# Vector-engine order in the quantised FFN tail: dequantisation moved one item further behind the scale search

A Trainium2 kernel in raw Bass, reviewed for correctness before it was run.

## The reference

~~~python
import numpy as np
import jax
import jax.numpy as jnp
def _softmax(x, axis=-1):
    return jax.nn.softmax(x, axis=axis)
def _gelu(x):
    return jax.nn.gelu(x, approximate=True)
def _silu(x):
    return jax.nn.silu(x)
def _sigmoid(x):
    return jax.nn.sigmoid(x)
def _layernorm(x, axis=-1, eps=1e-05):
    m = jnp.mean(x, axis=axis, keepdims=True)
    v = jnp.var(x, axis=axis, keepdims=True)
    return (x - m) / jnp.sqrt(v + eps)
def _scatter_add(tgt, idx, src, axis=0):
    return tgt.at[idx].add(src)
def _segment_sum(src, seg, n):
    return jax.ops.segment_sum(src, seg, n)
kernel_name = 'mk_xattn_ffn_d2_seqx_r8_c4bdf8'
def setup_inputs(seed: int=0):
    np.random.seed(seed)
    _w = jnp.asarray
    def _rec_inputs():
        import jax
        import jax.numpy as jnp
        _rk = jax.random.key(seed)
        x = -0.0003929 + 0.9999 * jax.random.normal(jax.random.fold_in(_rk, 1), (16, 64, 512), jnp.float32)
        _lenS = 64 - jax.random.randint(jax.random.fold_in(_rk, 7), (16,), 0, max(1, 64 // 4) + 1, jnp.int32)
        _lenS2 = 64 - jax.random.randint(jax.random.fold_in(_rk, 8), (16,), 0, max(1, 64 // 4) + 1, jnp.int32)
        _ctx_4096P = jax.random.normal(jax.random.fold_in(_rk, 11), (16, 16, 512), jnp.float32)
        _ctx_4096c = jax.random.dirichlet(jax.random.fold_in(_rk, 511), 0.3 * jnp.ones((16,), jnp.float32), (16, 64))
        _ctx_4096t = jnp.einsum('bsk,bkd->bsd', _ctx_4096c, _ctx_4096P)
        _ctx_4096t = _ctx_4096t * jax.lax.rsqrt(jnp.mean(jnp.square(_ctx_4096t)) + 1e-12) * 0.953939
        ctx_4096 = 2.81802e-05 + 1.00001 * (_ctx_4096t + 0.3 * jax.random.normal(jax.random.fold_in(_rk, 611), (16, 64, 512), jnp.float32))
        _validS = jnp.arange(64)[None, :] < _lenS[:, None]
        _validS2 = jnp.arange(64)[None, :] < _lenS2[:, None]
        _causal = jnp.tril(jnp.ones((64, 64), dtype=bool))
        mask_BxSxS2_ff0 = jnp.where(jnp.ones((16, 64, 64), dtype=bool), 0.0, -1000000000.0).astype(jnp.float32)
        return (x, ctx_4096, mask_BxSxS2_ff0)
    x, ctx_4096, mask_BxSxS2_ff0 = _rec_inputs()
    def _L0_xattn_setup():
        import jax, jax.numpy as jnp
        import numpy as np
        BS, SEQ, D_MODEL = (4, 128, 512)
        N_Q_HEADS, N_KV_HEADS, D_K, D_V = (32, 8, 128, 128)
        ROPE_BASE = 10000.0
        def _rotate_half(x):
            x1, x2 = jnp.split(x, 2, axis=-1)
            return jnp.concatenate([-x2, x1], axis=-1)
        def _apply_rope(x, pos0):
            d = x.shape[-1]
            seq = x.shape[2]
            inv_freq = 1.0 / ROPE_BASE ** (jnp.arange(0, d, 2, dtype=jnp.float32) / d)
            pos = (pos0 + jnp.arange(seq)).astype(jnp.float32)
            ang = pos[:, None] * inv_freq[None, :]
            cos = jnp.concatenate([jnp.cos(ang), jnp.cos(ang)], axis=-1)
            sin = jnp.concatenate([jnp.sin(ang), jnp.sin(ang)], axis=-1)
            return x * cos[None, None] + _rotate_half(x) * sin[None, None]
        key = jax.random.key(seed)
        ks = jax.random.split(key, 8)
        w_scale = 0.02
        return {'query': jax.random.normal(ks[0], (BS, SEQ, D_MODEL), dtype=jnp.float32), 'key': jax.random.normal(ks[1], (BS, SEQ, D_MODEL), dtype=jnp.float32), 'value': jax.random.normal(ks[2], (BS, SEQ, D_MODEL), dtype=jnp.float32), 'mask': jnp.zeros((BS, SEQ, SEQ), dtype=jnp.float32), 'wq': jax.random.normal(ks[3], (D_MODEL, N_Q_HEADS * D_K), dtype=jnp.float32) * w_scale, 'wk': jax.random.normal(ks[4], (D_MODEL, N_KV_HEADS * D_K), dtype=jnp.float32) * w_scale, 'wv': jax.random.normal(ks[5], (D_MODEL, N_KV_HEADS * D_V), dtype=jnp.float32) * w_scale, 'wo': jax.random.normal(ks[6], (N_Q_HEADS * D_V, D_MODEL), dtype=jnp.float32) * w_scale, 'curr_seq_pos': 0}
    _L0_xattn_all = _L0_xattn_setup()
    _L0_xattn_in = {k: v for k, v in _L0_xattn_all.items() if k in ('wq', 'wk', 'wv', 'wo')}
    del _L0_xattn_all
    def _L0_ffn_setup():
        import jax, jax.numpy as jnp
        import numpy as np
        HIDDEN = 512
        INTER = 1376
        def _ternary_quantize(w):
            scale = jnp.mean(jnp.abs(w))
            return jnp.clip(jnp.round(w / scale), -1.0, 1.0) * scale
        key = jax.random.key(seed)
        kx, kg, ku, kd = jax.random.split(key, 4)
        x = jax.random.normal(kx, (2, 256, HIDDEN), dtype=jnp.float32)
        w_gate = _ternary_quantize(jax.random.normal(kg, (INTER, HIDDEN), dtype=jnp.float32) * 0.02)
        w_up = _ternary_quantize(jax.random.normal(ku, (INTER, HIDDEN), dtype=jnp.float32) * 0.02)
        w_down = _ternary_quantize(jax.random.normal(kd, (HIDDEN, INTER), dtype=jnp.float32) * 0.02)
        return {'x': x, 'w_gate': w_gate, 'w_up': w_up, 'w_down': w_down}
    _L0_ffn_all = _L0_ffn_setup()
    _L0_ffn_in = {k: v for k, v in _L0_ffn_all.items() if k in ('w_gate', 'w_up', 'w_down')}
    del _L0_ffn_all
    def _L1_xattn_setup():
        import jax, jax.numpy as jnp
        import numpy as np
        HEADS = 32
        KV_HEADS = 8
        HEAD_DIM = 128
        EPS = 1e-06
        def rms_norm(x, w):
            var = jnp.mean(jnp.square(x.astype(jnp.float32)), axis=-1, keepdims=True)
            return (x.astype(jnp.float32) * jax.lax.rsqrt(var + EPS)).astype(x.dtype) * w
        key = jax.random.key(seed)
        ks = jax.random.split(key, 6)
        bsz, n_lat, seq, hidden = (8, 64, 512, 512)
        return {'latents': jax.random.normal(ks[0], (bsz, n_lat, hidden), jnp.float32), 'context': jax.random.normal(ks[1], (bsz, seq, hidden), jnp.float32), 'Wq': jax.random.normal(ks[2], (hidden, HEADS * HEAD_DIM), jnp.float32) * 0.02, 'Wk': jax.random.normal(ks[3], (hidden, KV_HEADS * HEAD_DIM), jnp.float32) * 0.02, 'Wv': jax.random.normal(ks[4], (hidden, KV_HEADS * HEAD_DIM), jnp.float32) * 0.02, 'Wo': jax.random.normal(ks[5], (HEADS * HEAD_DIM, hidden), jnp.float32) * 0.02, 'q_norm_w': jnp.ones((HEAD_DIM,), jnp.float32), 'k_norm_w': jnp.ones((HEAD_DIM,), jnp.float32)}
    _L1_xattn_all = _L1_xattn_setup()
    _L1_xattn_in = {k: v for k, v in _L1_xattn_all.items() if k in ('Wq', 'Wk', 'Wv', 'Wo', 'q_norm_w', 'k_norm_w')}
    del _L1_xattn_all
    def _L1_ffn_setup():
        import jax, jax.numpy as jnp
        import numpy as np
        EPS = 1e-05
        QMAX = 127.0
        def _fake_quant_lastdim(x):
            s = jnp.max(jnp.abs(x), axis=-1, keepdims=True) / QMAX
            s = jnp.maximum(s, 1e-08)
            q = jnp.clip(jnp.round(x / s), -QMAX, QMAX) * s
            return q
        def _dyn_quant_linear(x, w, b):
            xq = _fake_quant_lastdim(x)
            wq = _fake_quant_lastdim(w)
            return jnp.einsum('bti,oi->bto', xq, wq) + b
        def _layernorm(x, gamma, beta):
            mu = jnp.mean(x, axis=-1, keepdims=True)
            var = jnp.mean(jnp.square(x - mu), axis=-1, keepdims=True)
            return (x - mu) * jax.lax.rsqrt(var + EPS) * gamma + beta
        key = jax.random.key(seed)
        k1, k2, k3, k4, k5 = jax.random.split(key, 5)
        B, T, INTER, LLM = (8, 32, 512, 512)
        return {'vit_embeds': jax.random.normal(k1, (B, T, INTER), jnp.float32), 'gamma': jnp.ones((INTER,), jnp.float32), 'beta': jnp.zeros((INTER,), jnp.float32), 'w1': jax.random.normal(k2, (LLM, INTER), jnp.float32) * 0.02, 'b1': jax.random.normal(k3, (LLM,), jnp.float32) * 0.02, 'w3': jax.random.normal(k4, (LLM, LLM), jnp.float32) * 0.02, 'b3': jax.random.normal(k5, (LLM,), jnp.float32) * 0.02}
    _L1_ffn_all = _L1_ffn_setup()
    _L1_ffn_in = {k: v for k, v in _L1_ffn_all.items() if k in ('gamma', 'beta', 'w1', 'b1', 'w3', 'b3')}
    del _L1_ffn_all
    return {'x': x, 'ctx_4096': ctx_4096, 'mask_BxSxS2_ff0': mask_BxSxS2_ff0, 'L0_xattn_wq': _L0_xattn_in['wq'], 'L0_xattn_wk': _L0_xattn_in['wk'], 'L0_xattn_wv': _L0_xattn_in['wv'], 'L0_xattn_wo': _L0_xattn_in['wo'], 'L0_ffn_w_gate': _L0_ffn_in['w_gate'], 'L0_ffn_w_up': _L0_ffn_in['w_up'], 'L0_ffn_w_down': _L0_ffn_in['w_down'], 'L1_xattn_Wq': _L1_xattn_in['Wq'], 'L1_xattn_Wk': _L1_xattn_in['Wk'], 'L1_xattn_Wv': _L1_xattn_in['Wv'], 'L1_xattn_Wo': _L1_xattn_in['Wo'], 'L1_xattn_q_norm_w': _L1_xattn_in['q_norm_w'], 'L1_xattn_k_norm_w': _L1_xattn_in['k_norm_w'], 'L1_ffn_gamma': _L1_ffn_in['gamma'], 'L1_ffn_beta': _L1_ffn_in['beta'], 'L1_ffn_w1': _L1_ffn_in['w1'], 'L1_ffn_b1': _L1_ffn_in['b1'], 'L1_ffn_w3': _L1_ffn_in['w3'], 'L1_ffn_b3': _L1_ffn_in['b3']}
def reference(x, ctx_4096, mask_BxSxS2_ff0, L0_xattn_wq, L0_xattn_wk, L0_xattn_wv, L0_xattn_wo, L0_ffn_w_gate, L0_ffn_w_up, L0_ffn_w_down, L1_xattn_Wq, L1_xattn_Wk, L1_xattn_Wv, L1_xattn_Wo, L1_xattn_q_norm_w, L1_xattn_k_norm_w, L1_ffn_gamma, L1_ffn_beta, L1_ffn_w1, L1_ffn_b1, L1_ffn_w3, L1_ffn_b3):
    import jax
    import jax.numpy as jnp
    def _L0_xattn_ref(query, key, value, mask, wq, wk, wv, wo, curr_seq_pos):
        import jax, jax.numpy as jnp
        import numpy as np
        BS, SEQ, D_MODEL = (4, 128, 512)
        N_Q_HEADS, N_KV_HEADS, D_K, D_V = (32, 8, 128, 128)
        ROPE_BASE = 10000.0
        def _rotate_half(x):
            x1, x2 = jnp.split(x, 2, axis=-1)
            return jnp.concatenate([-x2, x1], axis=-1)
        def _apply_rope(x, pos0):
            d = x.shape[-1]
            seq = x.shape[2]
            inv_freq = 1.0 / ROPE_BASE ** (jnp.arange(0, d, 2, dtype=jnp.float32) / d)
            pos = (pos0 + jnp.arange(seq)).astype(jnp.float32)
            ang = pos[:, None] * inv_freq[None, :]
            cos = jnp.concatenate([jnp.cos(ang), jnp.cos(ang)], axis=-1)
            sin = jnp.concatenate([jnp.sin(ang), jnp.sin(ang)], axis=-1)
            return x * cos[None, None] + _rotate_half(x) * sin[None, None]
        bs, sq, _ = query.shape
        n_groups = N_Q_HEADS // N_KV_HEADS
        q = (query @ wq).reshape(bs, sq, N_Q_HEADS, D_K).transpose((0, 2, 1, 3))
        sk = key.shape[1]
        k = (key @ wk).reshape(bs, sk, N_KV_HEADS, 1, D_K)
        k = jnp.repeat(k, n_groups, axis=3).reshape(bs, sk, N_Q_HEADS, D_K).transpose((0, 2, 1, 3))
        v = (value @ wv).reshape(bs, sk, N_KV_HEADS, 1, D_V)
        v = jnp.repeat(v, n_groups, axis=3).reshape(bs, sk, N_Q_HEADS, D_V).transpose((0, 2, 1, 3))
        scale = jnp.sqrt(jnp.float32(D_K))
        q = _apply_rope(q, curr_seq_pos)
        k = _apply_rope(k, curr_seq_pos)
        raw = jnp.einsum('bhqd,bhkd->bhqk', q, k) / scale
        masked = raw + mask[:bs, None, curr_seq_pos:curr_seq_pos + sq, :sk]
        attn = jax.nn.softmax(masked, axis=-1)
        out = jnp.einsum('bhqk,bhkd->bhqd', attn, v)
        out = out.transpose((0, 2, 1, 3)).reshape(bs, sq, N_Q_HEADS * D_V)
        return out @ wo
    def _L0_ffn_ref(x, w_gate, w_up, w_down):
        import jax, jax.numpy as jnp
        import numpy as np
        HIDDEN = 512
        INTER = 1376
        def _ternary_quantize(w):
            scale = jnp.mean(jnp.abs(w))
            return jnp.clip(jnp.round(w / scale), -1.0, 1.0) * scale
        xf = x.astype(jnp.float32) / 128.0
        gate = jnp.einsum('bsh,ih->bsi', xf, w_gate)
        up = jnp.einsum('bsh,ih->bsi', xf, w_up)
        inter = jax.nn.silu(gate) * up
        inter_q = jnp.trunc(jnp.clip(inter * 128.0, -128.0, 127.0)).astype(jnp.int8)
        down = jnp.einsum('bsi,hi->bsh', inter_q.astype(jnp.float32), w_down)
        out = jnp.trunc(jnp.clip(down * 128.0, -128.0, 127.0)).astype(jnp.int8)
        return out
    def _L1_xattn_ref(latents, context, Wq, Wk, Wv, Wo, q_norm_w, k_norm_w):
        import jax, jax.numpy as jnp
        import numpy as np
        HEADS = 32
        KV_HEADS = 8
        HEAD_DIM = 128
        EPS = 1e-06
        def rms_norm(x, w):
            var = jnp.mean(jnp.square(x.astype(jnp.float32)), axis=-1, keepdims=True)
            return (x.astype(jnp.float32) * jax.lax.rsqrt(var + EPS)).astype(x.dtype) * w
        bsz, q_len, hidden = latents.shape
        kv = jnp.concatenate([context, latents], axis=1)
        kv_len = kv.shape[1]
        groups = HEADS // KV_HEADS
        q = (latents @ Wq).reshape(bsz, q_len, HEADS, HEAD_DIM).transpose(0, 2, 1, 3)
        k = (kv @ Wk).reshape(bsz, kv_len, KV_HEADS, HEAD_DIM).transpose(0, 2, 1, 3)
        v = (kv @ Wv).reshape(bsz, kv_len, KV_HEADS, HEAD_DIM).transpose(0, 2, 1, 3)
        q = rms_norm(q, q_norm_w)
        k = rms_norm(k, k_norm_w)
        qg = q.reshape(bsz, KV_HEADS, groups, q_len, HEAD_DIM)
        scale = 1.0 / np.sqrt(HEAD_DIM)
        scores = jnp.einsum('bhgqd,bhkd->bhgqk', qg, k) * scale
        probs = jax.nn.softmax(scores.astype(jnp.float32), axis=-1).astype(q.dtype)
        out = jnp.einsum('bhgqk,bhkd->bhgqd', probs, v)
        out = out.reshape(bsz, HEADS, q_len, HEAD_DIM).transpose(0, 2, 1, 3)
        out = out.reshape(bsz, q_len, HEADS * HEAD_DIM)
        return out @ Wo
    def _L1_ffn_ref(vit_embeds, gamma, beta, w1, b1, w3, b3):
        import jax, jax.numpy as jnp
        import numpy as np
        EPS = 1e-05
        QMAX = 127.0
        def _fake_quant_lastdim(x):
            s = jnp.max(jnp.abs(x), axis=-1, keepdims=True) / QMAX
            s = jnp.maximum(s, 1e-08)
            q = jnp.clip(jnp.round(x / s), -QMAX, QMAX) * s
            return q
        def _dyn_quant_linear(x, w, b):
            xq = _fake_quant_lastdim(x)
            wq = _fake_quant_lastdim(w)
            return jnp.einsum('bti,oi->bto', xq, wq) + b
        def _layernorm(x, gamma, beta):
            mu = jnp.mean(x, axis=-1, keepdims=True)
            var = jnp.mean(jnp.square(x - mu), axis=-1, keepdims=True)
            return (x - mu) * jax.lax.rsqrt(var + EPS) * gamma + beta
        h = _layernorm(vit_embeds, gamma, beta)
        h = _dyn_quant_linear(h, w1, b1)
        h = jax.nn.gelu(h, approximate=False)
        h = _dyn_quant_linear(h, w3, b3)
        return h
    x = x + _L0_xattn_ref(_layernorm(x, axis=-1), ctx_4096, ctx_4096, mask_BxSxS2_ff0, L0_xattn_wq, L0_xattn_wk, L0_xattn_wv, L0_xattn_wo, 0)
    x = x + _L0_ffn_ref(_layernorm(x, axis=-1), L0_ffn_w_gate, L0_ffn_w_up, L0_ffn_w_down)
    x = x + _L1_xattn_ref(_layernorm(x, axis=-1), ctx_4096, L1_xattn_Wq, L1_xattn_Wk, L1_xattn_Wv, L1_xattn_Wo, L1_xattn_q_norm_w, L1_xattn_k_norm_w)
    x = x + _L1_ffn_ref(_layernorm(x, axis=-1), L1_ffn_gamma, L1_ffn_beta, L1_ffn_w1, L1_ffn_b1, L1_ffn_w3, L1_ffn_b3)
    return x
_drawn_inputs = setup_inputs
def setup_inputs(seed=0):
    import zlib
    import numpy as np
    out = dict(_drawn_inputs(seed))
    spreads = {'L1_xattn_q_norm_w': (1.0, 0.6),
     'L1_xattn_k_norm_w': (1.0, 0.6),
     'L1_ffn_gamma': (1.0, 0.6),
     'L1_ffn_beta': (0.0, 0.587)}
    factors = {'L0_xattn_wq': 2.836, 'L0_xattn_wk': 2.849, 'L1_ffn_b1': 8.0, 'L1_ffn_b3': 3.116}
    for name, (base, spread) in spreads.items():
        noise = np.random.default_rng([zlib.crc32(name.encode()), seed]).standard_normal(out[name].shape)
        drawn = base * np.exp(spread * noise) if base else spread * noise
        out[name] = jnp.asarray(drawn.astype(out[name].dtype))
    for name, factor in factors.items():
        out[name] = (out[name] * factor).astype(out[name].dtype)
    return out
~~~

## The kernel before

This version passed the check below.

Parts that the change does not touch are left out, as marked.

~~~python
from contextlib import ExitStack
import concourse.bass as bass
from concourse import mybir
F32 = mybir.dt.float32
F32R = mybir.dt.float32r
BF16 = mybir.dt.bfloat16
I32 = mybir.dt.int32
ACT = mybir.ActivationFunctionType
ALU = mybir.AluOpType
AX = mybir.AxisListType
P = 128
NB, S, DM = 16, 64, 512
TOK = NB * S
NT = TOK // P
KT = DM // P
HD = 128
NQ, NKV = 32, 8
GROUP = NQ // NKV
BANK = 512
HALF = TOK // BANK
NBH = NB // HALF
INTER = 1376
SM_SCALE = float(HD) ** -0.5
LN_EPS = 1e-5
RMS_EPS = 1e-6
ROUND = 1.5 * 2.0 ** 23
QMAX = 127.0
# ... lines 28 to 44 left out
def split_product(eng, out, terms, first=True, last=True):
    n = 0
    for lhs_hi, lhs_lo, rhs_hi, rhs_lo in terms:
        for a, b in ((lhs_hi, rhs_hi), (lhs_lo, rhs_hi), (lhs_hi, rhs_lo)):
            ins = eng.matmul(out, a, b, start=(first and n == 0), stop=(last and n == 3 * len(terms) - 1))
            n += 1
    return ins
# ... lines 52 to 59 left out
RAW_SLOTS = 4
C_K, C_V, C_Q, C_O = 0, 1, 2, 2 + GROUP
CHUNKS = 2 + 2 * GROUP
# ... lines 63 to 65 left out
class AttentionWeights:
    def __init__(self, nc, st, scope, tag, wq, wk, wv, wo):
        self.raw = scope.enter_context(nc.sbuf_tensor(f"{tag}_w_raw", [P, RAW_SLOTS, BANK], F32))
        self.hi, self.lo = (scope.enter_context(nc.sbuf_tensor(f"{tag}_w_{n}", [P, CHUNKS, BANK], F32R))
# ... lines 70 to 112 left out
def load_inputs(nc, st, x, q_norm, k_norm, rope_cos, rope_sin, rope_cos_rows, rope_sin_rows):
    with ExitStack() as ctx:
        norm_w = ctx.enter_context(nc.sbuf_tensor("norm_w", [P, 2], F32))
# ... lines 116 to 147 left out
RSQRT_SEED = float(0x5F3759DF)
RSQRT_STEPS = 10
# ... lines 150 to 158 left out
def norm_columns(nc, st, tag, weights, together=False, ctx_t=None):
    with ExitStack() as ctx:
        def sb(name, shape, dt=F32):
            return ctx.enter_context(nc.sbuf_tensor(f"{tag}_{name}", shape, dt))
# ... lines 163 to 165 left out
        cols = [ctx.enter_context(nc.psum_tensor(f"{tag}_cols{i}", [P, BANK], F32)) for i in range(4)]
# ... lines 167 to 247 left out
class QuantFfn:
    ITEMS = [(l, t) for l in range(2) for t in range(NT)]
    FLIPS = [("w", 0, k) for k in range(KT)] + [("x", n) for n in range(2)] + [("w", 1, k) for k in range(KT)] + [
        ("x", n) for n in range(2, 16)]
    RING = 4
    LATE = (13, 15)
    def __init__(self, nc, st, scope, tag, gamma, beta, w1, b1, w3, b3, out):
        def sb(name, shape, dt=F32):
            return scope.enter_context(nc.sbuf_tensor(f"{tag}_{name}", shape, dt))
# ... lines 257 to 263 left out
        def on_keys(name, shape, dt=F32):
            return scope.enter_context(nc.sbuf_tensor(f"{tag}_{name}", shape, dt, side="right"))
# ... lines 266 to 272 left out
        self.var, self.rstd, self.tmp, self.shift = (sb(n, [P, NT]) for n in ("var", "rstd", "tmp", "shift"))
        self.top, self.scale, self.inv = (sb(n, [P, len(self.ITEMS)]) for n in ("top", "scale", "inv"))
        self.rows_landed, self.out_landed = sem("rows_landed"), sem("out_landed")
        self.w_landed = [sem(f"w_landed{l}") for l in range(2)]
# ... lines 277 to 292 left out
    def store(self, eng):
        stored = [0, 0]
        for n in range(NT, 2 * NT):
            t, late = self.ITEMS[n][1], int(n in self.LATE)
            stored[late] += 1
            eng.wait_ge(self.summed[late], stored[late])
# ... lines 299 to 369 left out
    def find_scale(self, eng, chain, n):
        l, t = self.ITEMS[n]
        if l == 0 and t < 4:
            eng.wait_ge(self.offset, t + 1)
# ... lines 374 to 384 left out
    def round(self, eng, n):
        l, t = self.ITEMS[n]
        eng.wait_ge(self.inverted, n + 1)
        eng.activation(self.y[:, t], self.y[:, t], ACT.Copy, scale=self.inv[:, n:n + 1], bias=ROUND).then_inc(self.lined, 1)
    def turn(self, eng, n):
        l, t = self.ITEMS[n]
        flip = self.flip_of["x", n]
        eng.wait_ge(self.lined, n + 1)
# ... lines 393 to 404 left out
    def multiply(self, eng, n):
        l, t = self.ITEMS[n]
        job = self.job_of["x", n]
        eng.wait_ge(self.copied, max(self.flip_of["x", n], self.flip_of["w", l, KT - 1]) + 1)
# ... lines 409 to 412 left out
        last.then_inc(self.proj_full, 1)
    def dequant(self, eng, n):
        l, t = self.ITEMS[n]
        job = self.job_of["x", n]
        eng.wait_ge(self.proj_full, job + 1)
# ... lines 418 to 420 left out
    def bias(self, eng, n):
        l, t = self.ITEMS[n]
        eng.wait_ge(self.proj_drained, self.job_of["x", n] + 1)
        eng.tensor_tensor(self.y[:, t], self.y[:, t], self.rows["b1"][:], ALU.add).then_inc(self.biased, 1)
    def gelu(self, eng, n):
        l, t = self.ITEMS[n]
        eng.wait_ge(self.biased, t + 1)
        eng.activation(self.y[:, t], self.y[:, t], ACT.Gelu).then_inc(self.gelued, 1)
    def finish(self, eng, n):
        l, t = self.ITEMS[n]
        eng.wait_ge(self.proj_drained, self.job_of["x", n] + 1)
        eng.wait_ge(self.based, t + 1)
        eng.tensor_tensor(self.st.x[:, t], self.st.x[:, t], self.y[:, t], ALU.add)\
           .then_inc(self.summed[int(n in self.LATE)], 1)
def attention(nc, st, tag, rope, weights, mask=None, tail=None):
    KL = S if rope else 2 * S
    KVH = NBH * KL // (2 * P)
    TKH = NBH * KL // BANK
    SJ = TJ = TKH
    UNITS = 4 * NKV
# ... lines 441 to 456 left out
    def number(*what):
        proj_job[what] = len(proj_job)
        if what[0] in ("kv", "q"):
            turn_job[what] = len(turn_job)
    def number_att(*what):
        att_job[what] = len(att_job)
        if what[0] != "out":
            turned_by[what] = len(turned_by)
    for j in range(KVH):
        number("kv", 0, 0, j)
# ... lines 467 to 486 left out
    if tail:
        for n in range(len(tail.ITEMS)):
            if n == 2:
                number("row", 1)
# ... lines 491 to 495 left out
    with ExitStack() as ctx:
        def sb(name, shape, dt=F32):
            return ctx.enter_context(nc.sbuf_tensor(f"{tag}_{name}", shape, dt))
# ... lines 499 to 516 left out
        proj = [ctx.enter_context(nc.psum_tensor(f"{tag}_proj{i}", [P, BANK], F32)) for i in range(4)]
        sco = [ctx.enter_context(nc.psum_tensor(f"{tag}_sco{i}", [P, BANK], F32)) for i in range(2)]
        att = [ctx.enter_context(nc.psum_tensor(f"{tag}_att{i}", [P, BANK], F32)) for i in range(2)]
# ... lines 520 to 557 left out
        def _(eng):
            if rope:
                for g in range(2):
                    eng.dma_start(mask_sb[64 * g:64 * g + 64], mask.rearrange("b q k -> q b k")).then_inc(mask_landed, 16)
            for n in range(RAW_SLOTS, len(weights.turns)):
                weights.load(eng, n)
            if rope:
# ... lines 565 to 570 left out
        def _(eng):
# ... lines 572 to 750 left out
            project(g, 1, 1, 0)
            turn(u + 1)
            weigh(u + 1)
            eng.wait_ge(sco_drained, SJ * UNITS)
            tail.turn_weights(eng, 0)
            tail.spread_weight_row(eng, 0)
            project(g, 1, 0, 1)
            project(g, 1, 1, 1)
            for p in range(2):
                project(g, 1, 2, p)
            for p in range(2):
                project(g, 1, 3, p)
            tail.turn(eng, 0)
            tail.turn(eng, 1)
            tail.multiply(eng, 0)
            tail.multiply(eng, 1)
            tail.turn_weights(eng, 1)
            tail.spread_weight_row(eng, 1)
            tail.turn(eng, 2)
            tail.turn(eng, 3)
            for n in range(2, len(tail.ITEMS)):
                tail.multiply(eng, n)
                if n + 2 < len(tail.ITEMS):
                    tail.turn(eng, n + 2)
        @block.vector
        def _(eng):
            chain = Chain(eng, chained)
            def rope_k(g, h, j):
                what = "kv", g, h, j
                job, r, half = proj_job[what], turn_job[what], HD // 2
                bank = proj[job % 4][:].rearrange("p (b w d) -> p b w d", b=2, w=2)
                a, b = (t[:, r % 2, 0:2 * HD].rearrange("p (b d) -> p b d", b=2) for t in (turn_a, turn_b))
                eng.wait_ge(v_copied, KVH * (2 * g + h) + j + 1)
                need(eng, rotated, r - 1)
                eng.tensor_tensor(a, bank[:, :, 0], st.rope_cos_rows[:].unsqueeze(1).broadcast_to([P, 2, HD]), ALU.mult)
                for src, dst in ((half, 0), (0, half)):
                    sin = st.rope_sin_rows[:, dst:dst + half].unsqueeze(1).broadcast_to([P, 2, half])
                    last = eng.tensor_tensor(b[:, :, dst:dst + half], bank[:, :, 0, src:src + half], sin, ALU.mult)
                last.then_inc(proj_drained, 1)
            def rope_q(u, i):
                job, r = proj_job["q", u, i], turn_job["q", u, i]
                bank = proj[job % 4][:].rearrange("p (b s) -> p b s", s=S)
                a, b = (t[:, r % 2].rearrange("p (b s) -> p b s", s=S) for t in (turn_a, turn_b))
                eng.wait_ge(proj_full, job + 1)
                need(eng, rotated, r - 1)
                eng.tensor_tensor(a, bank, st.rope_cos[:].unsqueeze(1).broadcast_to([P, NBH, S]), ALU.mult)
                for src, dst in ((64, 0), (0, 64)):
                    sin = st.rope_sin[src:src + 64].unsqueeze(1).broadcast_to([64, NBH, S])
                    last = eng.tensor_tensor(b[dst:dst + 64], bank[src:src + 64], sin, ALU.mult)
                last.then_inc(proj_drained, 1)
            def take_k(g, h, j):
                job, half = proj_job["kv", g, h, j], 2 * g + h
                bank = proj[job % 4][:].rearrange("p (b w d) -> p b w d", b=2, w=2)
                eng.wait_ge(v_copied, KVH * half + j + 1)
                eng.tensor_copy(k_rows[:, 2 * j:2 * j + 2], bank[:, :, 0]).then_inc(proj_drained, 1)
                if j % 2 == 1:
                    i = j // 2
                    eng.tensor_reduce(k_sum[:, 4 * i:4 * i + 4], k_squares[:, i], AX.X, ALU.add).then_inc(k_summed, 1)
                if j == KVH - 1:
                    eng.wait_ge(k_summed, 2 * half + 2)
                    chain.step(eng.tensor_scalar(k_mean[:], k_sum[:], 1.0 / HD, RMS_EPS, ALU.mult, ALU.add))
                    rsqrt(chain, eng, k_mean[:], k_rms[:], k_tmp[:]).then_inc(k_rooted, 1)
            def take_q(u, a):
                if rope:
                    return rope_q(u, a)
                job = proj_job["q", u, a]
                eng.wait_ge(q_squared, 2 * u + a + 1)
                eng.tensor_copy(q_cols[:, u % 4, :, a, :], proj[job % 4][:].rearrange("p (b s) -> p b s", s=S))\
                   .then_inc(proj_drained, 1)
            def q_means(u):
                if rope:
                    return
                job = proj_job["sum", u]
                eng.wait_ge(proj_full, job + 1)
                eng.tensor_scalar(q_mean[:, u % 2], proj[job % 4][:, 0:NBH], 1.0 / HD, RMS_EPS, ALU.mult, ALU.add)\
                   .then_inc(proj_drained, 1)
            def q_refine(u):
                if rope:
                    return
                eng.wait_ge(proj_drained, proj_job["sum", u] + 1)
                chain.step(rsqrt(chain, eng, q_mean[:, u % 2], q_rms[:, u % 2], q_tmp[:, u % 2]))
            def scale_scores(u):
                h = u % 4 // 2
                if not rope:
                    for i in range(SJ):
                        job, n = u * SJ + i, NBH // SJ
                        eng.wait_ge(sco_full, job + 1)
                        ins = eng.tensor_reduce(top[:, u % 2, n * i:n * (i + 1)],
                                                sco[job % 2][:].rearrange("p (b k) -> p b k", k=KL), AX.X, ALU.max)
                    chain.step(ins)
                    eng.scalar_tensor_tensor(low[:, u % 2], top[:, u % 2], -1.0, q_rms[:, u % 2], ALU.mult, ALU.mult)\
                       .then_inc(bounded, 1)
                    return
                eng.wait_ge(sco_full, u + 1)
                bank = sco[u % 2][:].rearrange("p (b k) -> p b k", k=KL)
                eng.scalar_tensor_tensor(probs[:, u % 2], bank, SM_SCALE, mask_sb[:, NBH * h:NBH * (h + 1)],
                                         ALU.mult, ALU.add).then_inc(sco_drained, 1)
                eng.wait_ge(sco_drained, u + 1)
                chain.step(eng.tensor_reduce(top[:, u % 2], probs[:, u % 2], AX.X, ALU.max))
                eng.tensor_tensor(probs[:, u % 2], probs[:, u % 2],
                                  top[:, u % 2].unsqueeze(2).broadcast_to([P, NBH, KL]), ALU.subtract)\
                   .then_inc(shifted, 1)
            def add_up(u):
                if rope:
                    eng.wait_ge(expd, u + 1)
                    chain.step(eng.tensor_reduce(total[:, u % 2], probs[:, u % 2], AX.X, ALU.add))
                    eng.reciprocal(total[:, u % 2], total[:, u % 2]).then_inc(inverted, 1)
                    return
                eng.wait_ge(sco_drained, SJ * (u + 1))
                eng.reciprocal(total[:, u % 2], total[:, u % 2]).then_inc(inverted, 1)
                eng.wait_ge(inverted, u + 1)
                half = probs[:, u % 2, NBH // 2:]
                eng.tensor_tensor(half, half, total[:, u % 2, NBH // 2:].unsqueeze(2)
                                  .broadcast_to([P, NBH // 2, KL]), ALU.mult).then_inc(normed_late, 1)
            def out_low(u):
                for i in range(2):
                    eng.wait_ge(out_rounded, 2 * u + i + 1)
                    bank = att_bank("out", u, i)[:].rearrange("p (b g s) -> p b g s", g=2, s=S)
                    eng.tensor_tensor(o_slice(o_lo, u, i), bank, raw(o_slice(o_hi, u, i)), ALU.subtract)\
                       .then_inc(out_drained, 1)
            def add_out(g, h, t):
                job, row = proj_job["out", g, h, t], 4 * h + t
                eng.wait_ge(proj_full, job + 1)
                eng.tensor_tensor(st.x[:, row], proj[job % 4][:], st.x[:, row], ALU.add).then_inc(proj_drained, 1)
                if g == NKV - 1:
                    eng.wait_ge(proj_drained, job + 1)
                    if tail:
                        tail.take_stats(eng, row)
                    else:
                        eng.bn_stats(st.stats[:, row], st.x[:, row]).then_inc(st.stats_done, 1)
            def take(what):
                if what[0] == "out":
                    add_out(*what[1:])
                elif rope:
                    rope_k(*what[1:])
                else:
                    take_k(*what[1:])
            if rope:
                eng.wait_ge(mask_landed, 32)
            for j in range(KVH):
                take(("kv", 0, 0, j))
            take_q(0, 0); take_q(0, 1)
            take_q(1, 0)
            q_means(0)
            take_q(1, 1)
            q_refine(0)
            for u in range(UNITS - 2):
                work = filling(*divmod(u, 4))
                scale_scores(u)
                take(work[0])
                q_means(u + 1)
                for what in work[1:-1]:
                    take(what)
                add_up(u)
                if len(work) > 1:
                    take(work[-1])
                q_refine(u + 1)
                take_q(u + 2, 0)
                take_q(u + 2, 1)
                out_low(u)
            u, g = UNITS - 2, NKV - 1
            scale_scores(u)
            add_out(g, 0, 0)
            q_means(u + 1)
            if not tail:
                add_out(g, 0, 1)
                add_up(u)
                q_refine(u + 1)
                add_out(g, 0, 2)
                scale_scores(u + 1)
                add_out(g, 0, 3)
                out_low(u)
                add_up(u + 1)
                out_low(u + 1)
                for t in range(4):
                    add_out(g, 1, t)
                return
            add_up(u)
            q_refine(u + 1)
            add_out(g, 0, 1)
            scale_scores(u + 1)
            tail.scale_weights(eng, chain, 0)
            add_up(u + 1)
            out_low(u)
            add_out(g, 0, 2)
            add_out(g, 0, 3)
            tail.scale_rows(eng, chain, 0)
            out_low(u + 1)
            tail.scale_weights(eng, chain, 1)
            tail.copy_weight_row(eng, 0)
            tail.find_scale(eng, chain, 0)
            add_out(g, 1, 0)
            add_out(g, 1, 1)
            tail.find_scale(eng, chain, 1)
            add_out(g, 1, 2)
            add_out(g, 1, 3)
            tail.scale_rows(eng, chain, 1)
            tail.find_scale(eng, chain, 2)
            tail.find_scale(eng, chain, 3)
            tail.dequant(eng, 0)
            tail.dequant(eng, 1)
            tail.copy_weight_row(eng, 1)
            for n in range(4, len(tail.ITEMS) + 2):
                if n < len(tail.ITEMS):
                    tail.find_scale(eng, chain, n)
                tail.dequant(eng, n - 2)
                if n - 2 in tail.LATE:
                    tail.finish(eng, n - 2)
        @block.scalar
        def _(eng):
            def round_w(g, *chunks):
                if g == NKV:
                    return
                for chunk in chunks:
                    weights.round_chunk(eng, weights.turn_of[g, chunk])
            def copy_v(g, h, j):
                job, half, pair = proj_job["kv", g, h, j], 2 * g + h, tile_of(h, j)
                bank = proj[job % 4][:].rearrange("p (b w d) -> p b w d", b=2, w=2)
                eng.wait_ge(proj_full, job + 1)
                if not rope:
                    if j % 2 == 0:
                        need(eng, k_summed, 2 * half + j // 2 - 1)
                    eng.activation(k_squares[:, j // 2, 2 * (j % 2):2 * (j % 2) + 2], bank[:, :, 0], ACT.Square)
                eng.activation(v_rows[:, pair:pair + 2], bank[:, :, 1], ACT.Copy).then_inc(v_copied, 1)
            def square_q(u, a):
                if rope:
                    return
                job = proj_job["q", u, a]
                eng.wait_ge(proj_full, job + 1)
                eng.activation(squares[:, u % 2, :, a, :], proj[job % 4][:].rearrange("p (b s) -> p b s", s=S), ACT.Square)\
                   .then_inc(q_squared, 1)
            def copy_keys(g, h):
                for i in range(TKH):
                    eng.wait_ge(keys_full, TKH * (2 * g + h) + i + 1)
                    part = slice((TKH * h + i) * BANK, (TKH * h + i + 1) * BANK)
                    eng.activation(k_cols[:, part], key_bank(g, h, i)[:], ACT.Copy,
                                   scale=1.0 if rope else st.qk_norm[:, 0:1]).then_inc(keys_copied, 1)
            def exponentials(u):
                if rope:
                    eng.wait_ge(shifted, u + 1)
                    eng.activation(probs[:, u % 2], probs[:, u % 2], ACT.Exp).then_inc(expd, 1)
                    return
                eng.wait_ge(bounded, u + 1)
                for b in range(NBH):
                    i, c = b // (NBH // SJ), b % (NBH // SJ)
                    one = slice(b, b + 1)
                    ins = eng.activation(probs[:, u % 2, b], sco[(u * SJ + i) % 2][:, c * KL:(c + 1) * KL], ACT.Exp,
                                         bias=low[:, u % 2, one], scale=q_rms[:, u % 2, one],
                                         accum_out=total[:, u % 2, one])
                    if c == NBH // SJ - 1:
                        ins.then_inc(sco_drained, 1)
            def copy_turned(u):
                for i in range(TJ):
                    slot = u % 2 if rope else i
                    eng.wait_ge(att_full, att_job["turn", u, i] + 1)
                    eng.activation(probs_t[:, slot], att_bank("turn", u, i)[:], ACT.Copy).then_inc(turned_copied, 1)
            def round_out(u):
                for i in range(2):
                    eng.wait_ge(att_full, att_job["out", u, i] + 1)
                    bank = att_bank("out", u, i)[:].rearrange("p (b g s) -> p b g s", g=2, s=S)
                    if i == 0:
                        g, h = u // 4, u % 4 // 2
                        done = (g, 0) if h == 1 else (g - 1, 1)
                        if done[0] >= 0:
                            eng.wait_ge(proj_full, proj_job["out", *done, 3] + 1)
                    eng.activation(o_slice(o_hi, u, i), bank, ACT.Copy).then_inc(out_rounded, 1)
            for j in range(KVH):
                copy_v(0, 0, j)
            round_w(0, C_Q + 2, C_Q + 3)
            square_q(0, 0); square_q(0, 1)
            copy_keys(0, 0)
            square_q(1, 0); square_q(1, 1)
            for u in range(UNITS - 2):
                g, n = divmod(u, 4)
                exponentials(u)
                for what in filling(g, n):
                    if what[0] == "kv":
                        copy_v(*what[1:])
                if n == 2:
                    round_w(g + 1, C_K, C_V, C_Q + 2, C_Q + 3)
                copy_turned(u)
                square_q(u + 2, 0)
                square_q(u + 2, 1)
                if keys_after(u):
                    copy_keys(*keys_after(u))
                round_out(u)
                if n == 1:
                    round_w(g + 1, C_Q, C_Q + 1)
                if n == 0:
                    round_w(g, *range(C_O, C_O + GROUP))
            u = UNITS - 2
            exponentials(u)
            copy_turned(u)
            exponentials(u + 1)
            round_out(u)
            if not tail:
                copy_turned(u + 1)
                round_out(u + 1)
                return
            tail.spread_scales(eng, 0)
            copy_turned(u + 1)
            round_out(u + 1)
            tail.copy_weights(eng, 0)
            for t in range(4):
                tail.normalise(eng, t)
            tail.spread_scales(eng, 1)
            tail.round(eng, 0)
            tail.round(eng, 1)
            tail.copy(eng, 0)
            tail.copy(eng, 1)
            tail.copy_weights(eng, 1)
            for t in range(4, NT):
                tail.normalise(eng, t)
            tail.round(eng, 2)
            tail.round(eng, 3)
            tail.copy(eng, 2)
            tail.copy(eng, 3)
            for n in range(4, len(tail.ITEMS)):
                tail.round(eng, n)
                if n - 4 < NT:
                    tail.gelu(eng, n - 4)
                tail.copy(eng, n)
        @block.gpsimd
        def _(eng):
            def split_w(g, *chunks):
                if g == NKV:
                    return
                for chunk in chunks:
                    weights.split_chunk(eng, weights.turn_of[g, chunk])
            def rotate(*what):
                if not rope:
                    return
                r = turn_job[what]
                eng.wait_ge(proj_drained, proj_job[what] + 1)
                if what[0] == "kv":
                    j = what[3]
                    dst = k_rows[:, 2 * j:2 * j + 2].rearrange("p t d -> p (t d)")
                    a, b = turn_a[:, r % 2, 0:2 * HD], turn_b[:, r % 2, 0:2 * HD]
                else:
                    u, g = what[1:]
                    dst = q_cols[:, u % 4, :, g, :]
                    a, b = (t[:, r % 2].rearrange("p (b s) -> p b s", s=S) for t in (turn_a, turn_b))
                eng.tensor_tensor(dst, a, b, ALU.add).then_inc(rotated, 1)
            def scale_keys(g, h):
                if rope:
                    return
                eng.wait_ge(k_rooted, 2 * g + h + 1)
                for i in range(TKH):
                    rows = k_rows[:, 4 * i:4 * i + 4]
                    eng.tensor_tensor(rows, rows, k_rms[:, 4 * i:4 * i + 4].unsqueeze(2).broadcast_to([P, 4, HD]), ALU.mult)\
                       .then_inc(k_scaled, 1)
            def normalise(u):
                eng.wait_ge(inverted, u + 1)
                n = NBH if rope else NBH // 2
                eng.tensor_tensor(probs[:, u % 2, 0:n], probs[:, u % 2, 0:n],
                                  total[:, u % 2, 0:n].unsqueeze(2).broadcast_to([P, n, KL]), ALU.mult)\
                   .then_inc(normed, 1)
            for j in range(KVH):
                rotate("kv", 0, 0, j)
            split_w(0, C_Q + 2, C_Q + 3)
            scale_keys(0, 0)
            for u in range(2):
                rotate("q", u, 0), rotate("q", u, 1)
            for u in range(UNITS - 2):
                g, n = divmod(u, 4)
                work = [what for what in filling(g, n) if what[0] == "kv"]
                for what in work[:-1]:
                    rotate(*what)
                normalise(u)
                for what in work[-1:]:
                    rotate(*what)
                if keys_after(u):
                    scale_keys(*keys_after(u))
                if n == 2:
                    split_w(g + 1, C_K, C_V)
                rotate("q", u + 2, 0)
                if n == 2:
                    split_w(g + 1, C_Q + 2, C_Q + 3)
                if n == 1:
                    split_w(g + 1, C_Q, C_Q + 1)
                if n == 0:
                    split_w(g, C_O, C_O + 1)
                rotate("q", u + 2, 1)
                if n == 0:
                    split_w(g, C_O + 2, C_O + 3)
            normalise(UNITS - 2)
            if not tail:
                normalise(UNITS - 1)
                return
            normalise(UNITS - 1)
            tail.round_weights(eng, 0)
            for t in range(4):
                tail.weigh(eng, t)
                tail.shift_rows(eng, t)
                if t == 1:
                    tail.round_weights(eng, 1)
            tail.base(eng, 0)
            tail.weigh(eng, 4)
            tail.weigh(eng, 5)
            tail.bias(eng, 0)
            tail.weigh(eng, 6)
            tail.bias(eng, 1)
            tail.weigh(eng, 7)
            tail.bias(eng, 2)
            tail.bias(eng, 3)
            for n in range(4, NT):
                tail.base(eng, n - 3)
                tail.bias(eng, n)
            for t in range(5, NT):
                tail.base(eng, t)
            for n in range(NT, 2 * NT):
                if n not in tail.LATE:
                    tail.finish(eng, n)
CF = (INTER + P - 1) // P
WIDE = INTER // P
REST = INTER - WIDE * P
class FfnWeights:
    def __init__(self, nc, st, scope, tag, w_gate_t, w_up_t, w_down_t):
        self.raw = scope.enter_context(nc.sbuf_tensor(f"{tag}_w_raw", [P, 3, KT * P], F32))
        self.gu_hi, self.gu_lo = (scope.enter_context(nc.sbuf_tensor(f"{tag}_gu_{n}", [P, 2, 2, KT, P], F32R))
                                  for n in ("hi", "lo"))
        self.down_hi, self.down_lo = (scope.enter_context(nc.sbuf_tensor(f"{tag}_down_{n}", [P, CF, DM], F32R))
# ... lines 1173 to 1207 left out
def int_ffn(nc, st, tag, weights):
    QBITS = 128.0
    PAIRS = 2 * HALF
    with ExitStack() as ctx:
        def sb(name, shape, dt=F32):
            return ctx.enter_context(nc.sbuf_tensor(f"{tag}_{name}", shape, dt))
# ... lines 1214 to 1217 left out
        banks = [ctx.enter_context(nc.psum_tensor(f"{tag}_bank{i}", [P, BANK], F32)) for i in range(8)]
# ... lines 1219 to 1233 left out
        STEPS = 2 * HALF
# ... lines 1235 to 1360 left out
def build(nc, a, out):
    st = State()
    with ExitStack() as ctx:
        st.sem = lambda name: ctx.enter_context(nc.semaphore(name))
        def sb(name, shape, dt=F32):
            return ctx.enter_context(nc.sbuf_tensor(name, shape, dt))
# ... lines 1367 to 1371 left out
        def columns_scope(tag, n, side="left"):
            scope = ExitStack()
            st.kv_hi, st.kv_lo = (scope.enter_context(nc.sbuf_tensor(f"{tag}_{part}", [P, KT, n], F32R, side=side))
                                  for part in ("hi", "lo"))
            return scope
        with columns_scope("kv0", 2 * TOK) as scope:
            st.rope_cos, st.rope_sin = (scope.enter_context(nc.sbuf_tensor(n, [P, S], F32)) for n in ("rope_cos", "rope_sin"))
            st.rope_cos_rows, st.rope_sin_rows = (
                scope.enter_context(nc.sbuf_tensor(n, [P, HD], F32)) for n in ("rope_cos_rows", "rope_sin_rows"))
# ... lines 1381 to 1395 left out
LAYOUT = [
# ... lines 1397 to 1404 left out
def kernel(**inputs):
# ... lines 1406 to 1417 left out
    arrays["rope_cos_rows"] = np.ascontiguousarray(np.tile(arrays["rope_cos"].T, (2, 1)))
    arrays["rope_sin_rows"] = np.ascontiguousarray(np.tile(np.concatenate([-np.sin(ang), np.sin(ang)]).astype(np.float32).T, (2, 1)))
    nc = bacc.Bacc("TRN2", target_bir_lowering=False, num_devices=1)
    aps = {n: nc.dram_tensor(f"in_{n}", v.shape, mybir.dt.from_np(v.dtype), kind="ExternalInput").ap()
           for n, v in arrays.items()}
    out = nc.dram_tensor("out_0", (NB, S, DM), F32, kind="ExternalOutput").ap()
# ... lines 1424 to 1427 left out
~~~

## The change

The Vector engine's tail loop now runs each `find_scale` three items ahead of the matching `dequant`, where it ran two ahead before. The scales of later rows are published sooner, so the Scalar engine's rounding and the Tensor engine's turns and products have more work ready. Only item 0 is dequantised before the second weight row is copied out. The loop is one trip longer so that it still covers items 1 to 15.

~~~diff
--- before.py
+++ after.py
@@ -947,16 +947,15 @@
             tail.scale_rows(eng, chain, 1)
             tail.find_scale(eng, chain, 2)
             tail.find_scale(eng, chain, 3)
             tail.dequant(eng, 0)
-            tail.dequant(eng, 1)
             tail.copy_weight_row(eng, 1)
-            for n in range(4, len(tail.ITEMS) + 2):
+            for n in range(4, len(tail.ITEMS) + 3):
                 if n < len(tail.ITEMS):
                     tail.find_scale(eng, chain, n)
-                tail.dequant(eng, n - 2)
-                if n - 2 in tail.LATE:
-                    tail.finish(eng, n - 2)
+                tail.dequant(eng, n - 3)
+                if n - 3 in tail.LATE:
+                    tail.finish(eng, n - 3)
         @block.scalar
         def _(eng):
             def round_w(g, *chunks):
                 if g == NKV:
~~~

## The check

The check is the build for the chip, then a run in the instruction-level simulator with its race detector on. The run must end, and the outputs must be finite and agree with the reference within bounds. The ways it can end:

A. it passes
B. a data race: two accesses to the same memory (SBUF, PSUM or DRAM) that nothing orders, a PSUM bank conflict among them
C. a semaphore race: a wait that different increments can meet, or an increment or clear that is not ordered with a wait and can change what the wait sees
D. deadlock or hang: instructions wait on each other for ever, whether the build finds the cycle, the simulator stops, or the run times out
E. NaN or inf turns up in an output or on the way
F. wrong values: finite, but they differ from the reference by more than the check allows
G. a read of memory that was never written or still holds another tile's data, or an access out of bounds
H. the build refuses the kernel: no space, an operand or instruction that the hardware rules do not allow, or a check of the builder such as low-precision accumulation
I. the chip stops the program with an error

## The review, before the run

**Coverage of items.** `range(4, len(tail.ITEMS) + 3)` gives n = 4..18, so `dequant(n - 3)` covers 1..15. With `tail.dequant(eng, 0)` every item is dequantised once. `finish` still runs for 13 and 15, directly after their own dequant. Safe.

**Deadlock.** `find_scale(8 + t)` needs `gelu(t)`, then `bias(t)`, then `dequant(t)`. By that trip the Vector engine has finished `dequant(t + 4)`.

By the four-bank rotation, `multiply(n)` for n ≥ 6 needs the bank that `dequant(n - 4)` released. `dequant(n - 3)` needs only `multiply(n - 3)`, whose turns need scales up to n - 2. GpSimd's `weigh(7)` follows `bias(1)`, and `dequant(1)` comes before `find_scale(7)`. No cycle found.

**PSUM banks and `proj_drained`.** This is the place that deserves the least trust. Banks are `proj[job % 4]`. `proj_drained` is a plain count, so a wait for `job + 1` means that job is drained only if jobs are drained in numbering order.

The numbering loop has `if n == 2: number("row", 1)`. If x0 is job J, then x1 is J+1, row 1 is J+2, x2 is J+3, x3 is J+4 and x4 is J+5. The Tensor engine keeps that order: `tail.multiply(eng, 0)`, `tail.multiply(eng, 1)`, `tail.spread_weight_row(eng, 1)`, then items from 2.

The old Vector order was dequant 0, dequant 1, `copy_weight_row(eng, 1)`, dequant 2, which matches. The new order is dequant 0, `copy_weight_row(eng, 1)`, `find_scale(4)`, dequant 1. The body of `copy_weight_row` is not shown. Row jobs hold places in the count that later waits use, so it must add one to `proj_drained`.

| after | count | jobs really drained |
|---|---|---|
| dequant 0 | J+1 | through x0 |
| copy_weight_row 1 | J+2 | x0 and row 1, **not x1** |
| dequant 1 | J+3 | through row 1 |

Between the last two rows, a wait for J+2 is met too early. Two consumers use that value:

- **`bias(1)` on GpSimd** runs `eng.wait_ge(self.proj_drained, self.job_of["x", n] + 1)`, which is J+2. It then reads and writes `self.y[:, t]` for t = 1. `dequant(1)` writes the same slice later, on another engine. GpSimd's earlier work (`weigh(6)`, `bias(0)`) depends only on dequant 0. Nothing orders the two accesses. If bias goes first, it adds to the rounded quantised row, and dequant then overwrites the sum.
- **`multiply(4)` on the Tensor engine** has job J+5 and shares the bank of J+1, so its reuse wait is also J+2. Its other inputs follow `find_scale(4)`, which now precedes `dequant(1)`. By that wait and those inputs alone, writing that bank is not ordered after the Vector read of x1's product.

No other semaphore closes this for `bias(1)`. The counts of `lined`, `copied`, `inverted` and `proj_full` for x1 say that it was produced, not that it was consumed. `gelu(1)` follows `biased`, so it inherits the fault. From `dequant(1)` on, the count agrees with the numbering again, so only this one value is wrong.

**Semaphore race.** All drain increments shown come from the Vector engine in program order, and no increment competes with another. The count is deterministic but stands for the wrong job. That makes it a data race.

**Other buffers.** `scale` and `inv` have one column per item, so finding scales further ahead overwrites nothing. Row 1 was already copied before dequant 2..7 in the old version, so it cannot share storage with row 0's scales. Shapes, dtypes, allocations and the arithmetic are unchanged. Every address read was written at some time, so no NaN or unwritten read is expected.

**First symptom.** GpSimd has roughly `bias(0)` and `weigh(6)` to do while the Vector engine does the row copy, `find_scale(4)` and `dequant(1)`. The actual timing may go either way, and values could be wrong too. A detector that follows semaphore ordering should report the unordered access first.

Chances: A 4%, B 86%, C 3%, D 2%, E 0.5%, F 3.5%, G 0.5%, H 0.3%, I 0.2%.

Forecast: B

## The result

The version failed with a data race.

~~~text
RaceCondition: Single-core race (core 0)
WRITE(ffn1_y) without proper synchronization with prior op WRITE(ffn1_y) which is Pool instruction #450, but this WRITE is only synchronized with Pool instructions through #446.
Prior Instruction I-18260 :  PL TensorTensor wait:S[att1_proj_drained]>=227 out=[dt.float32@ffn1_y_set+512:[[4096, 128], [1, 512]]] in=[dt.float32@ffn1_y_set+512:[[4096, 128], [1, 512]], dt.float32@ffn1_b1_set:[[512, 128], [1, 512]]] op=AluOpType.add  update:S[ffn1_biased]++1
Current Instruction I-16559 : DVE TensorScalarPtr wait:S[att1_proj_drained]>=221 out=[dt.float32@ffn1_y_set+512:[[4096, 128], [1, 512]]] in=[dt.float32@att1_proj2_set:[[512, 128], [1, 512]], dt.float32@ffn1_scale_set+1:[[16, 128], [1, 1]], dt.float32@ffn1_w_row_set:[[1024, 128], [1, 512]]] op0=AluOpType.mult reverse0=False op1=AluOpType.mult reverse1=False apply_transpose=False is_tensor_scalar_addr=False is_scalar_tensor_tensor=True is_tensor_tensor_scan=False negate_second_output=False  update:S[att1_proj_drained]++1
~~~

## The repair

A later version passed the same check. Against the failing version:

~~~diff
--- before.py
+++ after.py
@@ -942,20 +942,22 @@
             add_out(g, 1, 0)
             add_out(g, 1, 1)
             tail.find_scale(eng, chain, 1)
             add_out(g, 1, 2)
             add_out(g, 1, 3)
             tail.scale_rows(eng, chain, 1)
             tail.find_scale(eng, chain, 2)
             tail.find_scale(eng, chain, 3)
             tail.dequant(eng, 0)
+            tail.dequant(eng, 1)
             tail.copy_weight_row(eng, 1)
-            for n in range(4, len(tail.ITEMS) + 3):
+            tail.find_scale(eng, chain, 4)
+            for n in range(5, len(tail.ITEMS) + 3):
                 if n < len(tail.ITEMS):
                     tail.find_scale(eng, chain, n)
                 tail.dequant(eng, n - 3)
                 if n - 3 in tail.LATE:
                     tail.finish(eng, n - 3)
         @block.scalar
         def _(eng):
             def round_w(g, *chunks):
                 if g == NKV:
~~~

## Why

**The fault.** The change takes `tail.dequant(eng, 1)` away from its place before `tail.copy_weight_row(eng, 1)`. Item 1 is then dequantised in the first trip of the loop, n = 4, as `tail.dequant(eng, n - 3)`, after the row copy and `find_scale(4)`.

`proj_drained` is a plain count over four rotating banks. A wait for `job + 1` means "this job is drained" for every job only while the Vector engine drains jobs in the order in which they were numbered.

**The numbers.** The prior instruction in the message is an add of `ffn1_b1` into `ffn1_y_set+512`, row t = 1. That is `bias(1)`, and it waits for `att1_proj_drained` >= 227. From `self.job_of["x", n] + 1`, x1 is job 226. Since 226 % 4 = 2, its bank is `att1_proj2_set`, which the current instruction reads.

The loop that numbers the jobs has `if n == 2: number("row", 1)`. So x0 is 225, x1 is 226, row 1 is 227 and x2 is 228.

| step on the Vector engine | before | after |
|---|---|---|
| `dequant(0)` | 226 | 226 |
| next | `dequant(1)`: 227 | `copy_weight_row(1)`: 227 |
| next | `copy_weight_row(1)`: 228 | `find_scale(4)`, then `dequant(1)`: 228 |

The message shows that `dequant(1)` carries `update:S[att1_proj_drained]++1`. Yet `bias(1)` had its 227 without it, so another increment stood in. The row copy is the job that moved ahead. Its body is not printed, but the count needs it to add one.

**The message.** GpSimd passes the wait at 227 and adds b1 into row 1 while x1 is still in PSUM. The Vector engine then runs `dequant(1)`, which writes the same 512 columns. Its printed wait is `att1_proj_drained` >= 221, an earlier value of the Vector engine's own count. The detector finds it synchronised with Pool only through #446, while the bias is #450, and stops.

**What follows from it.** With the bias first, `dequant(1)` overwrites the sum and b1 is lost for row 1. `gelu(1)` stands after `round(5)` in the Scalar code, and `round(5)` waits for the sixth increment of `inverted`. If `find_scale(5)` gives that increment, gelu reads the row after `dequant(1)` and works on a row without b1. Lines of `find_scale` are left out, so this is not settled.

**The repair.** The line `tail.dequant(eng, 1)`, put back before the row copy, removes the race. The drains are again x0 (226), x1 (227), row 1 (228). The 227 that `bias(1)` waits for is now the increment of `dequant(1)` itself, so this is a cure and does not merely silence the check.

The other two edits are bookkeeping that the moved line requires. `range(5, len(tail.ITEMS) + 3)` gives dequant 2 to 15, where a start at 4 would dequantise item 1 twice. `tail.find_scale(eng, chain, 4)` supplies the search that the dropped trip held. The lead of three items stays from item 2 on, so that lead was not the fault.

**Not settled.** The run stopped at the first race. `multiply(4)`, job 230 on the same bank 2, stands after `turn(5)` in the Tensor code, which waits for `round(5)`, so it cannot overwrite x1's product too early if `find_scale(5)` gives the sixth increment of `inverted`; the lines that would show this are left out. No output of the failing version was compared.

## On a chip

It would probably do harm: the Trainium skill's architecture page says that the engines run in parallel and synchronise only through semaphores, and by the code the wait at 227 can be met before `dequant(1)` has run. If the bias lands first, row tile 1 loses b1 and the output is wrong; if it lands wholly after `dequant(1)`, row tile 1 keeps b1. This rests on that page and the code; no chip run is shown.

## The review in hindsight

The review was right, and the step that decided it was laying the numbering (x0, x1, row 1, x2) beside the new drain order. That showed that a count of J+2 no longer covers x1. It named `bias(1)` against `dequant(1)` on row 1, the pair that the tool reported, with J = 225.

One statement was firmer than the text allowed. It says of `multiply(4)` that "its reuse wait is also J+2", but that wait is not printed; it is only what four rotating banks suggest.

It also says "`gelu(1)` follows `biased`, so it inherits the fault". That holds for the lost bias. The Scalar order, which it did not look at, adds a limit: `gelu(1)` comes after `round(5)`, whose scale presumably comes from `find_scale(5)`, which stands after `dequant(1)` in the Vector code. Gelu would then inherit the lost bias, but probably not the race itself. Neither point affects the forecast.

## What to carry to other kernels

When one counting semaphore reports the progress of several kinds of job, a wait for `job + 1` holds for every job only while the consumer finishes jobs in the order in which they were numbered. After moving a consumer, write the numbering and the new finishing order side by side, including small jobs such as a row copy that also take a number. A software pipeline can be made deeper, but while the numbering and the waits stay as they are the move must not carry one job past another that shares its count.
